# A change to a kernel

A Trainium2 kernel in raw Bass. Each change is traced through the code before it is run; then its result is given, and at the end why.

## The inputs

From the reference program:

~~~python
kernel_name = 'mk_decoder_postln_d1_seqx_r4_000eb5'
~~~

The reference program's inputs, by name, type and shape:

~~~text
x: float32 [1, 2048, 256]
ctx_1024: float32 [1, 1601, 256]
L0_attn_Wq: float32 [256, 512]
L0_attn_Wk: float32 [256, 512]
L0_attn_Wv: float32 [256, 512]
L0_attn_Wo: float32 [512, 256]
L0_attn_bo: float32 [256]
L0_xattn_Wq: float32 [256, 256]
L0_xattn_bq: float32 [256]
L0_xattn_Wk: float32 [256, 256]
L0_xattn_bk: float32 [256]
L0_xattn_Wv: float32 [256, 256]
L0_xattn_bv: float32 [256]
L0_xattn_Wo: float32 [256, 256]
L0_xattn_bo: float32 [256]
L0_ffn_gate_w: float32 [16, 256]
L0_ffn_w1: float32 [16, 128, 256]
L0_ffn_w3: float32 [16, 128, 256]
L0_ffn_w2: float32 [16, 256, 128]
L0_ffn_sw1: float32 [128, 256]
L0_ffn_sw3: float32 [128, 256]
L0_ffn_sw2: float32 [256, 128]
~~~

## The kernel

This version passes the check below. Parts that the changes do not touch are left out, as marked.

~~~python
from contextlib import ExitStack
import concourse.bass as bass
from concourse import mybir
F32 = mybir.dt.float32
BF16 = mybir.dt.bfloat16
F32R = mybir.dt.float32r
I32 = mybir.dt.int32
U32 = mybir.dt.uint32
ALU = mybir.AluOpType
ACT = mybir.ActivationFunctionType
X = mybir.AxisListType.X
XY = mybir.AxisListType.XY
P = 128
SEQ, DIM = 2048, 256
KEYS = 1601
TILES = SEQ // P
CHUNK = 512
CHUNKS = SEQ // CHUNK
TPC = CHUNK // P
DK = DIM // P
# ... lines 21 to 24 left out
C_HEADS, C_DH = 16, 16
C_SCALE = C_DH ** -0.5
GROUP = 4
GROUPS = C_HEADS // GROUP
KT = -(-KEYS // P)
LASTK = KEYS - (KT - 1) * P
VW = P // GROUP
SPLIT = 3
LEVELS = 2
SROWS = SPLIT * C_DH
MROW = P // 2 - 1
Q_LEVEL = (0, 1, 0)
K_LEVEL = (0, 0, 1)
SIDES = 2
HALF = P // SIDES
PAIRS = GROUP // SIDES
# ... lines 41 to 44 left out
PER_STEP = UNITS // KT
LEAD = KT + 2
FRONT = TILES + 8
# ... lines 48 to 54 stand in the diff
MOVE_NUM_AT = 3
INVERT_AT = 6
MOVE_DEN_AT = 7
DEN = CHUNK * GROUP // P
EXPERTS, HID, TOPK = 16, 128, 4
# ... lines 60 to 67 left out
STAGE_TILES = tuple(TPC * STAGE_OF.count(s) for s in range(STAGES))
STAGE_FIRST = tuple(TPC * STAGE_OF.index(s) for s in range(STAGES))
STAGE_HALF = tuple(n // 2 for n in STAGE_TILES)
# ... lines 71 to 109 left out
def krows(kt):
    return P if kt < KT - 1 else LASTK
def buffer(G):
    return (G + 1) % GROUPS
assert SLOT_TILES <= LISTED <= P and X_SLOTS % Y_SIGNALS == 0 and Y_SLOTS % Y_SIGNALS == 0
assert len(WORK) == TILES + SLOT_TILES and KNOWN_OWNERS % EXPERT_LOAD == 0
assert LASTK > 0 and REST * TPC <= CHUNK and UNITS == PER_STEP * KT
def decoder_layer(nc, a, out):
    with ExitStack() as ctx:
        def sb(name, shape, dt=F32):
            return ctx.enter_context(nc.sbuf_tensor(name, shape, dt))
        def sem(name):
            return ctx.enter_context(nc.semaphore(name))
        kparts_d = nc.dram_tensor("kparts_d", (LEVELS, DIM, KEYS), F32).ap()
        qparts_d = nc.dram_tensor("qparts_d", (LEVELS, DIM, SEQ), F32).ap()
# ... lines 125 to 128 left out
        zeros_d = nc.dram_tensor("zeros_d", (P, TILES * EXPERTS), F32).ap()
# ... lines 130 to 136 left out
        x_sb = x_rows[:, :, 0:DIM]
# ... lines 138 to 156 left out
        bo_row, bv_row, boc_row = rows[:, 0, :], rows[:, 1, :], rows[:, 2, :]
# ... lines 158 to 168 left out
        before = sb("before", [P, P], F32R)
# ... lines 170 to 174 left out
        which = sb("which", [P, TILES, TOPK])
        as_written = ExitStack()
        KW, VALS = C_HEADS // SIDES * KEYS, KT * C_HEADS * VW
        region1 = as_written.enter_context(nc.sbuf_tensor("region1", [P, KW + VALS], F32))
# ... lines 179 to 193 left out
        in_key_product.enter_context(nc.sbuf_tensor("place_of_ekT_and_xk", [P, EK_XK], F32))
        xT_part = in_key_product.enter_context(nc.sbuf_tensor("xT_part", [P, LEVELS, DK, SEQ], F32R))
        wk_part = in_key_product.enter_context(nc.sbuf_tensor("wk_part", [P, LEVELS, DK, S_HID], F32R))
        in_key_product.enter_context(nc.sbuf_tensor(
            "rest_of_region1", [P, KW + VALS - EK_XK - LEVELS * DK * (SEQ + S_HID)], F32))
        x_part = in_key_product.enter_context(nc.sbuf_tensor("x_part", [P, LEVELS, TILES, DIM], F32R))
        in_key_product.close()
        in_context = ExitStack()
        in_context.enter_context(nc.sbuf_tensor("place_of_ekT_and_xk_still", [P, EK_XK], F32))
        ek_part = in_context.enter_context(nc.sbuf_tensor("ek_part", [P, LEVELS, EK_RING, CHUNK], F32R))
        in_context.close()
        for_experts = ExitStack()
        w_all = for_experts.enter_context(
            nc.sbuf_tensor("w_all", [P, (EXPERTS + W_GAP) * W_PARTS, DIM], F32))
# ... lines 208 to 211 left out
        kstack = sb("kstack", [P, C_HEADS // SIDES, KEYS], F32R)
        sb("place_of_vals_and_prob", [P, VALS + 3 * GROUP * CHUNK])
# ... lines 214 to 217 left out
        wq_part = in_attention.enter_context(nc.sbuf_tensor("wq_part", [P, LEVELS, DK, S_HID], F32R))
        xq_part = in_attention.enter_context(nc.sbuf_tensor("xq_part", [P, LEVELS, XQ_RING, DK, P], F32R))
# ... lines 220 to 257 left out
        def sems(*names):
            return [sem(n) for n in names]
        ld_xT = sems(*(f"ld_xT{n}" for n in range(CHUNKS)))
        ld_wk, ld_w, ld_x, ld_ctx, ld_bias, idle_ready = sems("ld_wk", "ld_w", "ld_x", "ld_ctx", "ld_bias", "idle_ready")
        (consts_ready, zeros_ready, x_biased, kT_ready, kmax_ready, k_exp, xk_ready, xk_copied, ekT_ready,
         ek_copied, ctx_ready, ctx_copied, fold_ready, fold_copied) = sems(
            "consts_ready", "zeros_ready", "x_biased", "kT_ready", "kmax_ready", "k_exp", "xk_ready",
            "xk_copied", "ekT_ready", "ek_copied", "ctx_ready", "ctx_copied", "fold_ready", "fold_copied")
        rounded, key_split, x_split, ek_split = sems("rounded", "key_split", "x_split", "ek_split")
# ... lines 267 to 273 stand in the diff
            "b_var", "b_rstd", "x1_ready", "x1T_ready", "x1T_copied", "qp_ready", "qf_copied", "q_split")
        q_written = sems(*(f"q_written{f}" for f in range(DK)))
        q_stacked = sems(*(f"q_stacked{g}" for g in range(GROUPS)))
        (max_scores, max_read, neg_ready, max_stacked, ring_full, ring_read,
         pv_done, num_copied, num_moved, den_in, attn_ready, den_ready, den_written, den_moved, last_attn_ready, max_written, co_ready, co_read, c_var,
         c_rstd, x2_ready) = sems(
# ... lines 280 to 282 left out
        gate_centred, gate_exp, zero_ready, chosen_ready, slots_ready, order_ready, order_written, order_in = sems(
            "gate_centred", "gate_exp", "zero_ready", "chosen_ready", "slots_ready", "order_ready", "order_written",
            "order_in")
        cleared_rows, sorted_cleared, x1_biased = sems("cleared_rows", "sorted_cleared", "x1_biased")
        scattered = [sems(f"scattered{s}a", f"scattered{s}b") for s in range(STAGES)]
        ld_we = sems(*(f"ld_we{n}" for n in range(EXPERTS // 4)))
        ld_ws = sem("ld_ws")
        ld_in = sems(*(f"ld_in{n}" for n in range(X_SIGNALS)))
        y_stored = sems(*(f"y_stored{n}" for n in range(Y_SIGNALS)))
        ld_given = sems(*(f"ld_given{n}" for n in range(G_SLOTS)))
        x2T_ready, x2T_copied, logits_ready, logits_copied, rank_ready, rank_copied = sems(
            "x2T_ready", "x2T_copied", "logits_ready", "logits_copied", "rank_ready",
            "rank_copied")
        (xT_ready, xT_copied, h_ready, tanh_ready, silu_ready, act_ready, actT_ready, actT_copied,
         y_done, y_copied, shared_added, combined, d_var, d_rstd, out_ready, out_written) = sems(
# ... lines 298 to 300 left out
        num_turned, rows_divided, attn_turned, half_attn_ready = sems(
# ... lines 302 to 305 left out
        STEPS = CHUNKS * GROUPS * KT
        CHUNK_STEPS = GROUPS * KT
        def units_until(step):
            return min(CHUNKS * GROUPS * UNITS, PER_STEP * (step + 1 + LEAD))
        EXTRA = {}
        PROJ_AT = (12, 15, 18, 21)
        for c in range(CHUNKS - 1):
# ... lines 313 to 320 left out
            for at, what, which_one in jobs:
                assert first + at not in EXTRA
# ... lines 323 to 328 left out
        LAST_GROUP = KT * (CHUNKS * GROUPS - 1)
        WIDE_FROM = STEP_SLOT[LAST_GROUP]
        WIDE_RING = tuple((WIDE_FROM + k) % 3 for k in range(3)) + (4, 5, 6, 7)
        assert units_until(LAST_GROUP - 3) == CHUNKS * GROUPS * UNITS
# ... lines 333 to 340 left out
            return slot(step, GROUP)
        def unit_bank(u):
# ... lines 343 to 352 stand in the diff
        def units_at(i):
            return [2 * (i - FIRST_UNIT_AT) + n for n in range(2)] if i >= FIRST_UNIT_AT else [None, None]
        LAST = {1: (("proj", 0), ("proj", 1)), 6: (("x2T", 0), ("x2T", 1)), 7: (("logits", 0),), 11: (("rank", 0),)}
        IN_TURN = []
        for i in range(-AHEAD, len(WORK) + BEHIND):
            IN_TURN.extend(LAST.get(i, ()))
            if i + AHEAD < len(WORK):
                IN_TURN.append(("tile", i + AHEAD))
        def turn_bank(what, k):
            return bank(4 + IN_TURN.index((what, k)) % 2)
        def shared_until(i):
            return sum(kind == "shared" for kind, _ in WORK[:i])
        def experts_until(i):
            return sum(kind == "expert" for kind, _ in WORK[:i])
# ... lines 367 to 369 left out
        for i, t in COMBINE_AT.items():
# ... lines 371 to 375 left out
            else:
                i = len(WORK) - TILES + t
                assert WORK[i] == ("shared", t)
# ... lines 379 to 388 left out
        assert sum(len(rows) for rows in SORT_AT.values()) == GATE_FIRST * TOPK and max(SORT_AT) < STEPS
        LOADS_AT = {}
        for G, places in ((13, ((4, 0), (5, 1), (10, 2), (11, 3))),
                          (14, ((4, 4), (5, 5), (6, 6), (8, 7), (10, 12), (11, 13), (12, 14))),
                          (15, ((1, 15), (4, 8), (5, 9), (8, 10), (9, 11)))):
            for kt, e in places:
                LOADS_AT[KT * G + kt] = e
# ... lines 396 to 400 left out
        def unit(u):
            G, v = divmod(u, UNITS)
            if v >= TPC * PAIRS * MAIN:
                return G, v - TPC * PAIRS * MAIN, None, MAIN
# ... lines 405 to 411 stand in the diff
                                kparts_d[K_LEVEL[b], f * P:(f + 1) * P, :].rearrange("(h s d) n -> s d h n", s=SIDES, d=C_DH)[side]
                                ).then_inc((k_stacked, k_rest)[f], 16)
        @block.sync
        def _(sp):
# ... lines 416 to 420 left out
            sp.dma_start(x_sb[:, :, :], a["x"].rearrange("(t p) n -> p t n", p=P)).then_inc(ld_x, 16)
# ... lines 422 to 425 left out
            for row, name in ((bo_row, "L0_attn_bo"), (bv_row, "L0_xattn_bv"), (boc_row, "L0_xattn_bo")):
                sp.dma_start(row[:, :], a[name].rearrange("(a n) -> a n", a=1).broadcast_to([P, DIM])).then_inc(ld_bias, 16)
            sp.dma_start(bq_c[:, :], a["bq2"]).then_inc(ld_bias, 16)
            sp.dma_start(bk_c[:, :], a["bk2"]).then_inc(ld_bias, 16)
            for k in range(DK):
                sp.dma_start(gate_wT[:, k, :], a["gateT"][k * P:(k + 1) * P, :]).then_inc(ld_bias, 16)
            sp.wait_ge(zero_ready, 3)
            sp.dma_start(ones_d, ones[:, :].bitcast(F32)).then_inc(ones_written, 16)
            sp.dma_start(zeros_d, zero_gate[:, :, :].rearrange("p t e -> p (t e)")).then_inc(zeros_written, 16)
# ... lines 435 to 456 stand in the diff
                    sp.dma_start(qstack[HALF * side + SROWS:HALF * side + MROW, first:last, :, :].bitcast(F32)
# ... lines 458 to 463 stand in the diff
                if G == GROUPS - 1:
                    for f in range(DK):
                        sp.wait_ge(q_written[f], 16 * CHUNKS)
                    clear_queries(buffer(G), buffer(G) + 1)
                if G >= 4:
                    sp.wait_ge(ring_full, emptied(KT * (G - 3) - 1, GROUP - 1))
                for b in range(SPLIT):
                    for side in range(SIDES):
                        row = HALF * side + C_DH * b
                        sp.dma_start(
                            qstack[row:row + C_DH, buffer(G), :, :].bitcast(F32),
                            qparts_d[Q_LEVEL[b], g * GROUP * C_DH:(g + 1) * GROUP * C_DH, c * CHUNK:(c + 1) * CHUNK
                                     ].rearrange("(h s d) n -> s d h n", s=SIDES, d=C_DH)[side]
                        ).then_inc(q_stacked[g], 16)
            def stack_max(G):
                sp.wait_ge(neg_ready, G + 1)
                if G >= 2:
                    sp.wait_ge(max_stacked, 16 * SIDES * (G - 1))
                sp.dma_start(max_d[G % 2].rearrange("w (a q) -> a w q", q=VW), negT[:, G % 2, :]).then_inc(max_written, 16)
                sp.wait_ge(max_written, 16 * (G + 1))
                for side in range(SIDES):
                    row = HALF * side + MROW
                    sp.dma_start(
                        qstack[row:row + 1, buffer(G), :, :].bitcast(F32).rearrange("o p n -> o (p n)"),
                        max_d[G % 2].rearrange("(o s w) n -> o s (w n)", o=2, s=SIDES)[0:1, side]).then_inc(max_stacked, 16)
            def move_num(G):
                c, g = divmod(G, GROUPS)
                k, first = divmod(g * GROUP * C_DH, P)
# ... lines 492 to 496 left out
                sp.dma_start(den[:, G % 2, :], numT[C_DH:P:VW, :].rearrange("h (r n) -> h r n", n=DEN)
                             ).then_inc(den_in, 16)
                for h in range(GROUP):
                    sp.dma_start(num_c[first + C_DH * h:first + C_DH * (h + 1), k, :],
                                 numT[VW * h:VW * h + C_DH, :]).then_inc(num_moved, 16)
# ... lines 502 to 507 left out
            def spread_den(G):
                k, first = divmod(G % GROUPS * GROUP * C_DH, P)
                sp.wait_ge(den_written, 16 * (G + 1))
                sp.dma_start(den_c[first:first + GROUP * C_DH, k, :],
                             den_d[G % 2].rearrange("h (o n) -> h o n", o=1).broadcast_to([GROUP, C_DH, CHUNK])
# ... lines 513 to 525 left out
            def load_expert(e):
                place = W_PARTS * (e if e < BELOW else e + W_GAP)
                for n, name in enumerate(("w1T", "w3T")):
# ... lines 529 to 531 left out
            def load_shared():
                for n, name in enumerate(("sw1T", "sw3T")):
# ... lines 534 to 552 left out
            def all_sorted(stage):
                for half in range(2):
                    sp.wait_ge(scattered[stage][half], 16 * TOPK * STAGE_HALF[stage])
# ... lines 556 to 587 left out
            for s in range(STEPS):
# ... lines 589 to 602 left out
                if s == KT + 6:
# ... lines 604 to 608 left out
                if s in LOADS_AT:
                    e = LOADS_AT[s]
                    if e < BELOW:
                        sp.wait_ge(ring_full, emptied(KT * G - 1, GROUP - 1))
                    else:
                        sp.wait_ge(pv_done, KT * (CHUNKS * GROUPS - 2))
# ... lines 615 to 617 left out
            for i in range(-X_AHEAD, len(WORK) + BEHIND):
# ... lines 619 to 624 left out
                for t in NORMED_AT.get(i - 1, ()):
# ... lines 626 to 635 left out
        def _(pool):
# ... lines 637 to 641 left out
            pool.memset(context, 0.0).then_inc(zeros_ready, 1)
# ... lines 643 to 662 left out
            for t in range(0, TILES, TPC):
                some = slice(t, t + TPC)
# ... lines 665 to 682 stand in the diff
                pool.tensor_tensor(rstd[:, at:at + w], var_eps[:, at:at + w], half_neg[:, 0:w],
                                   ALU.pow).then_inc(done, 1)
            def mark(stage, half, j):
                n = STAGE_HALF[stage]
                at = STAGE_FIRST[stage] + half * n
                if j >= 1:
                    pool.wait_ge(scattered[stage][half], 16 * j * n)
# ... lines 690 to 692 left out
            def scatter(stage, half, t, j):
                row = last_rows[:, j, t - GATE_FIRST, :] if stage == STAGES - 1 else x_rows[:, t, :]
                pool.indirect_dma_start(out=sorted_d[:, :],
                                        out_offset=bass.IndirectOffsetOnAxis(ap=slots[:, t, j:j + 1], axis=0),
                                        in_=row, in_offset=None).then_inc(scattered[stage][half], 16)
# ... lines 698 to 701 left out
            def copy_last_rows(j):
                pool.wait_ge(x2_ready, TILES)
                link(pool.tensor_copy(last_rows[:, j, :, 0:DIM], x_sb[:, GATE_FIRST:TILES, :]))
            def sort_row(stage, j, t):
                half, first = divmod(t, STAGE_HALF[stage])
# ... lines 707 to 709 left out
                if first == 0 and stage < STAGES - 1:
                    mark(stage, half, j)
                scatter(stage, half, STAGE_FIRST[stage] + t, j)
# ... lines 713 to 738 left out
            def add_value_bias(t):
                r = krows(t)
                pool.wait_ge(vc_copied, t + 1)
                pool.tensor_tensor(vals[0:r, :, t, :, 0:C_DH], vals[0:r, :, t, :, 0:C_DH],
                                   bv_row[0:r, :].rearrange("p (g h d) -> p g h d", g=GROUPS, h=GROUP),
                                   ALU.add).then_inc(vals_ready, 1)
            def split_query_tile(t):
                n = t % XQ_RING
# ... lines 747 to 756 stand in the diff
                    pool.tensor_scalar(x_sb[:, t, :], resid[:, t % 2, :], meanvar[:, t % TPC, 0:1],
                                       rstd[:, t % TPC:t % TPC + 1], ALU.subtract, ALU.mult).then_inc(x1_ready, 1)
                for c, f in queries_at(i - 1):
# ... lines 760 to 762 left out
                    half = slice(f * CHUNK, (f + 1) * CHUNK)
                    pool.tensor_tensor(qpart[:, 1, half], qf[:, half], qpart[:, 0, half].bitcast(F32), ALU.subtract).then_inc(q_split, 1)
                t = i - TURN_X - 1
                if 0 <= t < TILES:
                    pool.wait_ge(x1T_ready, t + 1)
# ... lines 768 to 778 stand in the diff
            def divide(c, k):
                pool.wait_ge(den_moved, 16 * (GROUPS * c + GROUPS // DK * (k + 1)))
# ... lines 781 to 784 left out
            def add_attention(c, t):
                at = TPC * c + t
                pool.wait_ge(ring_read, extra_slot("proj", (c, t)) + 1)
                pool.tensor_tensor(x_sb[:, at, :], proj[:, t, :], x_sb[:, at, :], ALU.add).then_inc(co_read, 1)
            def normalise(c):
                pool.wait_ge(c_rstd, c + 1)
                for t in range(TPC):
                    at = TPC * c + t
                    pool.tensor_scalar(x_sb[:, at, :], x_sb[:, at, :], meanvar[:, t, 0:1], rstd[:, t:t + 1],
                                       ALU.subtract, ALU.mult).then_inc(x2_ready, 1)
            for s in range(STEPS):
                c, at = divmod(s, CHUNK_STEPS)
                if at == 2 * KT + 9:
# ... lines 798 to 836 left out
        def _(act):
# ... lines 838 to 855 left out
            act.wait_ge(xk_ready, 1)
            for k in range(DK):
                act.activation(xk[:, k, :], bank(6 + k), ACT.Copy).then_inc(xk_copied, 1)
            act.wait_ge(ld_bias, 16 * 7)
            def copy_keys(f):
                act.wait_ge(kc_ready, f + 1)
                act.activation(kf[:, f, :], psum[:, 4 * f * CHUNK:4 * f * CHUNK + KEYS], ACT.Identity,
                               bias=bk_c[:, f:f + 1]).then_inc(kc_copied, 1)
            def copy_values(t):
                r = krows(t)
                act.wait_ge(vc_ready, t + 1)
                act.activation(vals[0:r, :, t, :, 0:C_DH],
                               bank(vals_bank(t))[0:r, 0:DIM].rearrange("p (g h d) -> p g h d", g=GROUPS, h=GROUP),
                               ACT.Copy).then_inc(vc_copied, 1)
            copy_keys(0)
            for i in range(FRONT):
                if i in STACKED_AT:
                    f = STACKED_AT.index(i)
                    act.wait_ge(k_written, 16 * LEVELS * (f + 1))
                    stack_keys(act, f, 1)
                for c, f in queries_at(i - 1):
                    act.wait_ge(qp_ready, DK * c + f + 1)
                    if c == 0:
                        act.wait_ge(k_written, 16 * LEVELS * DK)
                    else:
                        act.wait_ge(q_split, DK * (c - 1) + f + 1)
                        act.wait_ge(q_written[f], 16 * c)
# ... lines 883 to 892 stand in the diff
                        act.wait_ge(qn_ready, i - 1)
                    for h in range(S_HEADS):
                        head = slice(h * S_DH, (h + 1) * S_DH)
# ... lines 896 to 910 left out
                if 0 <= t < TILES:
                    act.wait_ge(qT_ready, t + 1)
# ... lines 913 to 918 stand in the diff
                    act.wait_ge(den_in, 16 * G)
                    act.wait_ge(num_moved, 16 * GROUP * G)
# ... lines 921 to 931 left out
            def copy_logits(c, half, n):
                act.wait_ge(ring_full, n + 1)
                at = TPC * c + 2 * half
# ... lines 935 to 947 left out
            def copy_attended():
                act.wait_ge(attn_turned, 1)
                act.activation(attnT[HALF:P, DK - 1, :], bank(NUM_BANK)[HALF:P, :], ACT.Copy).then_inc(last_attn_ready, 1)
# ... lines 951 to 1048 left out
        def _(pe):
# ... lines 1050 to 1053 left out
            for f, n in KEY_ORDER:
                if f >= 2 and n == 0:
                    pe.wait_ge(k_exp, f - 1)
                columns = slice(n * CHUNK, (n + 1) * CHUNK)
# ... lines 1058 to 1062 left out
                else:
                    pe.wait_ge(key_split, SPLIT_ORDER.index(n) + 2)
                    for k in range(DK):
                        for m, (w_level, x_level) in enumerate(PARTS):
# ... lines 1067 to 1083 left out
            for t in range(TILES + 2):
# ... lines 1085 to 1092 left out
                if t >= 2:
                    u = t - 2
                    pe.wait_ge(ek_split, u + 1)
                    pe.wait_ge(x_split, u // TPC + 1)
                    for k in range(DK):
                        for m, (x_level, e_level) in enumerate(PARTS):
# ... lines 1099 to 1101 left out
            mm.then_inc(xk_ready, 1)
# ... lines 1103 to 1116 left out
            def query(i):
                if i >= 2:
                    pe.wait_ge(q_exp, i - 1)
                pe.wait_ge(x_split, TILES // TPC + 2 + max(0, i - XQ_RING + 1))
                for k in range(DK):
                    for m, (x_level, w_level) in enumerate(PARTS):
                        mm = pe.matmul(bank(i % 2), xq_part[:, x_level, i % XQ_RING, k, :], wq_part[:, w_level, k, :],
# ... lines 1124 to 1140 stand in the diff
            cross_keys(1, 1).then_inc(kc_ready, 1)
            def max_unit(u):
                G, p, qt, n = unit(u)
                g = G % GROUPS
                if u % UNITS == 0:
# ... lines 1146 to 1154 stand in the diff
                    pe.wait_ge(max_read, u - 1)
                if u == ONE_PAIR:
# ... lines 1157 to 1162 stand in the diff
                tiles = range(TPC) if qt is None else (qt,)
                w = REST if qt is None else CHUNK
                keys = slice(KEYS - REST, KEYS) if qt is None else slice(n * CHUNK, (n + 1) * CHUNK)
                for at, t in enumerate(tiles):
                    for side in range(SIDES):
                        rows_of = slice(HALF * side, HALF * side + MROW)
                        mm = pe.matmul(bank(unit_bank(u) + side)[:, at * w:(at + 1) * w],
                                       qstack[rows_of, buffer(G), p, t * P:(t + 1) * P],
                                       kstack[rows_of, g * PAIRS + p, keys], start=True, stop=True)
                mm.then_inc(max_scores, 1)
            for i in range(FRONT):
# ... lines 1174 to 1176 left out
                if first is not None:
                    max_unit(first)
# ... lines 1179 to 1187 stand in the diff
                                       start=(f == 0), stop=(f == SF - 1))
                    mm.then_inc(y_ready, 1)
                t = i - TURN_X
                if 0 <= t < TILES:
                    pe.wait_ge(x1_ready, t + 1)
                    if t == 0:
                        pe.wait_ge(kc_copied, 2)
                    else:
                        pe.wait_ge(x1T_copied, t)
                    for k in range(DK):
                        mm = pe.transpose(bank(4)[:, k * P:(k + 1) * P], x_sb[:, t, k * P:(k + 1) * P], ident[:, :])
                    mm.then_inc(x1T_ready, 1)
                for t in vals_at(i):
                    value(t)
# ... lines 1202 to 1210 stand in the diff
                                          qnorm[:, t % 2, f * P:(f + 1) * P], ident[:, :])
                    mm.then_inc(qT_ready, 1)
# ... lines 1213 to 1222 left out
            def ring_free(n):
# ... lines 1224 to 1226 left out
                elif k >= 3:
                    pe.wait_ge(max_read, CHUNKS * GROUPS * UNITS)
                elif n >= 3:
                    pe.wait_ge(ring_read, n - 2)
            def scores(s, j):
                G, kt = divmod(s, KT)
                g, r = G % GROUPS, krows(kt)
                n = slot(s, j)
                if kt == 0 and j == 0:
                    pe.wait_ge(max_stacked, 16 * SIDES * (G + 1))
                ring_free(n)
                p, side = divmod(j, SIDES)
                rows = slice(HALF * side, HALF * side + MROW + 1)
                pe.matmul(ring(n)[0:r], kstack[rows, g * PAIRS + p, kt * P:kt * P + r],
                          qstack[rows, buffer(G), p, :], start=True, stop=True).then_inc(ring_full, 1)
            def weigh(s, half):
                G, kt = divmod(s, KT)
                g, r = G % GROUPS, krows(kt)
                q = slice(half * CHUNK // 2, (half + 1) * CHUNK // 2)
                if half == 0:
# ... lines 1247 to 1249 left out
                for j in range(GROUP):
                    mm = pe.matmul(bank(NUM_BANK)[VW * j:VW * (j + 1), q], vals[0:r, g, kt, j, :],
                                   prob[0:r, s % 3, j, q], start=(kt == 0 and half == 0), stop=(kt == KT - 1 and half == 1))
                if half == 1:
                    mm.then_inc(pv_done, 1)
            def weigh_whole(s):
                G, kt = divmod(s, KT)
# ... lines 1257 to 1260 left out
                for j in range(GROUP):
                    mm = pe.matmul(bank(NUM_BANK)[VW * j:VW * (j + 1), :], vals[0:r, g, kt, j, :],
                                   prob[0:r, s % 3, j, :], start=(kt == 0), stop=(kt == KT - 1))
# ... lines 1264 to 1271 left out
            def turn_x2(c, k, n):
                pe.wait_ge(x2_ready, TPC * (c + 1))
                ring_free(n)
                for t in range(TPC):
                    mm = pe.transpose(ring(n)[:, t * P:(t + 1) * P],
                                      x_sb[:, TPC * c + t, k * P:(k + 1) * P], ident[:, :])
                mm.then_inc(ring_full, 1)
            def gate_logits(c, half, n):
                pe.wait_ge(ring_read, extra_slot("x2T", (c, 1)) + 1)
                ring_free(n)
                if c == 0:
                    pe.wait_ge(ld_bias, 16 * 7)
# ... lines 1284 to 1347 left out
            def turn_free(what, k):
# ... lines 1349 to 1358 left out
                elif had == "logits":
                    pe.wait_ge(logits_copied, 1)
                elif had == "rank":
                    pe.wait_ge(rank_copied, 1)
            def turn_rows(i):
# ... lines 1364 to 1368 left out
                else:
                    pe.wait_ge(x2_ready, v + 1)
                    rows = x_sb[:, v, :]
# ... lines 1372 to 1420 left out
            def behind_scores(s):
                what, arg = EXTRA.get(s, (None, None))
# ... lines 1423 to 1425 left out
                elif what == "x2T":
                    turn_x2(*arg, n)
                elif what == "logits":
                    gate_logits(*arg, n)
# ... lines 1430 to 1442 stand in the diff
                    max_unit(u)
                scores(s, 0)
# ... lines 1445 to 1463 left out
            for i in range(-AHEAD, len(WORK) + BEHIND):
                if i == 0:
                    turn_attended()
                for what, k in LAST.get(i, ()):
# ... lines 1468 to 1470 left out
                    elif what == "x2T":
                        last_x2(k)
                    elif what == "logits":
                        last_logits()
                    elif what == "rank":
# ... lines 1476 to 1489 left out
        def _(dve):
# ... lines 1491 to 1496 left out
            def split_xT(n):
                columns = slice(n * CHUNK, (n + 1) * CHUNK)
                dve.wait_ge(rounded, SPLIT_ORDER.index(n) + 2)
# ... lines 1500 to 1505 left out
            for f in range(SF):
                for piece in range(CHUNKS):
                    dve.wait_ge(kT_ready, KEY_ORDER.index((f, piece)) + 1)
# ... lines 1509 to 1521 left out
            dve.wait_ge(zeros_ready, 1)
            for half in (0, S_DH):
                dve.tensor_copy(context[half:half + S_DH, :, half:half + S_DH],
                                bank(4)[half:half + S_DH, :].rearrange("p (f n) -> p f n", f=SF)
                                [:, :, half:half + S_DH]).then_inc(ctx_copied, 1)
# ... lines 1527 to 1531 left out
            def split_keys(f):
                dve.wait_ge(kc_copied, f + 1)
                link(dve.tensor_scalar(kpart[:, 0, f, :], kf[:, f, :], C_SCALE, None, ALU.mult))
# ... lines 1535 to 1541 stand in the diff
            qmax = [small[:, 32 * b:32 * b + S_HEADS] for b in range(2)]
            qsum = [small[:, 32 * b + 8:32 * b + 8 + S_HEADS] for b in range(2)]
# ... lines 1544 to 1546 left out
            def spread(ap):
                return ap.rearrange("p (h o) -> p h o", o=1).broadcast_to([P, S_HEADS, S_DH])
            def read_max(u):
                G, p, qt, n = unit(u)
                dve.wait_ge(max_scores, u + 1)
                both = bank(unit_bank(u), SIDES).rearrange("p (b n) -> p b n", b=SIDES)
# ... lines 1553 to 1558 left out
            for i in range(FRONT):
# ... lines 1560 to 1569 left out
                if 0 <= t < TILES:
                    dve.wait_ge(y_ready, t + 1)
                    dve.wait_ge(x_biased, t + 1)
                    if t >= 2:
                        dve.wait_ge(x1_ready, t - 1)
                    dve.tensor_tensor(resid[:, t % 2, :], bank(3)[:, 0:DIM], x_sb[:, t, :], ALU.add).then_inc(y_read, 1)
                    dve.wait_ge(y_read, t + 1)
                    norm_stats(resid[:, t % 2, :], t % TPC, None, None)
                    dve.tensor_scalar(var_eps[:, t % TPC:t % TPC + 1], meanvar[:, t % TPC, 1:2], EPS, None,
# ... lines 1579 to 1586 stand in the diff
                    link(dve.reciprocal(qrec[i % 2], qsum[i % 2]))
                    if i >= 2:
# ... lines 1589 to 1601 left out
            def divide_before_last():
                k, G = DK - 1, CHUNKS * GROUPS - 1
                dve.memset(attended[:, :, 0:HALF], 0.0)
                dve.wait_ge(den_moved, 16 * G)
                dve.wait_ge(num_moved, 16 * GROUP * G)
                dve.tensor_tensor(attnT[0:HALF, k, :], num_c[0:HALF, k, :], den_c[0:HALF, k, :], ALU.mult
                                  ).then_inc(half_attn_ready, 1)
            def divide_rows():
                by_head = bank(2).rearrange("p (t h w) -> p t h w", t=TPC, h=GROUP)
                dve.wait_ge(num_turned, 1)
                link(dve.reciprocal(share_of[:, :, :], by_head[:, :, :, C_DH]))
                dve.tensor_tensor(attended[:, :, HALF:P].rearrange("p t (h d) -> p t h d", h=GROUP), by_head[:, :, :, 0:C_DH],
                                  share_of[:, :, :].rearrange("p t (h o) -> p t h o", o=1).broadcast_to([P, TPC, GROUP, C_DH]),
                                  ALU.mult).then_inc(rows_divided, 1)
            def add_attention(c, t):
                at = TPC * c + t
                dve.wait_ge(ring_read, extra_slot("proj", (c, t)) + 1)
                dve.tensor_tensor(x_sb[:, at, :], proj[:, t, :], x_sb[:, at, :], ALU.add).then_inc(co_read, 1)
            def add_last_attention(pair):
                at = GATE_FIRST + PAIR * pair
                dve.wait_ge(co_ready, pair + 1)
                dve.tensor_tensor(x_sb[:, at:at + PAIR, :], turn_bank("proj", pair).rearrange("p (t n) -> p t n", t=PAIR),
                                  x_sb[:, at:at + PAIR, :], ALU.add).then_inc(co_read, 1)
            def attended_stats(c, t):
                at = TPC * c + t
                dve.wait_ge(co_read, GATE_FIRST + t // PAIR + 1 if c == CHUNKS - 1 else at + 1)
                norm_stats(x_sb[:, at, :], t, None, None)
            def normalise(c, rsig, done):
                dve.wait_ge(rsig, c + 1)
                for t in range(TPC):
                    dve.tensor_scalar(x_sb[:, TPC * c + t, :], x_sb[:, TPC * c + t, :], meanvar[:, t, 0:1],
# ... lines 1633 to 1635 left out
            def wide(ap, n):
                return ap.rearrange("p (t o) -> p t o", o=1).broadcast_to([P, n, EXPERTS])
# ... lines 1638 to 1873 left out
            def add_given(t):
                n = t % G_SLOTS
                half = TOPK // 2
# ... lines 1877 to 2048 left out
~~~

## The check

Each version is built for the chip and then run in the instruction-level simulator with its race detector on. The run must end, and the outputs must be finite and agree with the reference within bounds. A version can fail by a data race, a semaphore race, a deadlock, NaN or inf, wrong values, a read of memory that it has not written, or a refusal by the build. The simulator fills memory that was never written with NaN and refuses most reads of bytes that still belong to an earlier tile.

## Change 1, to the kernel above

~~~diff
--- before.py
+++ after.py
@@ -48,7 +48,9 @@
 TURN_Q, ATTEND, TURN_X = 1, 3, 5
 QUERIES_AT = 9
 FIRST_UNIT_AT = 13
-STACKED_AT = (3, 16)
+STACKED_AT = (5, 16)
+KEYS_SPLIT_AT = (1, 3)
+KEY_PLACES = C_HEADS // SIDES
 UNITS_IN_LOOP = 2 * (FRONT - FIRST_UNIT_AT)
 ONE_PAIR = 6
 STACK_MAX_AT = 11
@@ -267,7 +269,7 @@
         kc_ready, kc_copied, k_split, k_written, k_stacked, vc_ready, vc_copied, vals_ready, ones_written = sems(
             "kc_ready", "kc_copied", "k_split", "k_written", "k_stacked", "vc_ready", "vc_copied", "vals_ready",
             "ones_written")
-        zeros_written, k_cleared, q_cleared, k_rest = sems("zeros_written", "k_cleared", "q_cleared", "k_rest")
+        zeros_written, keys_cleared, q_cleared, k_rest = sems("zeros_written", "keys_cleared", "q_cleared", "k_rest")
         (q_ready, q_max, q_exp, qn_ready, qT_ready, qT_copied, y_ready, y_read, b_var, b_rstd,
          x1_ready, x1T_ready, x1T_copied, qp_ready, qf_copied, q_split) = sems(
             "q_ready", "q_max", "q_exp", "qn_ready", "qT_ready", "qT_copied", "y_ready", "y_read",
@@ -343,10 +345,14 @@
             if u < ONE_PAIR:
                 return 6
             return (0 if u < UNITS else 4, 6)[u % 2]
+        VALUES_AT = {17: (0,), 18: (1,), 19: (2, 3), 20: (4, 5), 23: (6, 7)}
+        VALUES_BEHIND_LOOP = range(8, KT)
+        VALUES_CLEARED_AT = 3
+        assert sorted(sum(VALUES_AT.values(), ()) + tuple(VALUES_BEHIND_LOOP)) == list(range(KT))
         def vals_bank(t):
-            return (2 if t < 5 else 6) + t % 2
+            return 2 if t < 2 else 2 + t % 2
         def vals_at(i):
-            return [t for t in (2 * i + 1, 2 * i + 2) if t < KT]
+            return VALUES_AT.get(i, ())
         def queries_at(i):
             c, f = divmod(i - QUERIES_AT, TPC)
             return [(c, f)] if 0 <= c < CHUNKS and f < DK else []
@@ -405,7 +411,8 @@
             qt, rest = divmod(v, PAIRS * MAIN)
             return (G, rest // MAIN, qt, rest % MAIN)
         def stack_keys(queue, f, side):
-            half = slice(C_HEADS // SIDES // DK * f, C_HEADS // SIDES // DK * (f + 1))
+            half = slice(KEY_PLACES // DK * f, KEY_PLACES // DK * (f + 1))
+            queue.wait_ge(keys_cleared, 1 + KEY_PLACES // DK * f)
             for b in range(SPLIT):
                 row = HALF * side + C_DH * b
                 queue.dma_start(kstack[row:row + C_DH, half, :].bitcast(F32),
@@ -435,22 +442,20 @@
             sp.wait_ge(ones_written, 16)
             sp.wait_ge(zeros_written, 16)
             sp.wait_ge(ctx_ready, 1)
-            def clear_keys():
+            def ones_in_keys():
+                sp.wait_ge(keys_cleared, 1 + KEY_PLACES // DK)
                 for side in range(SIDES):
                     row = HALF * side + MROW
                     sp.dma_start(kstack[row:row + 1, :, :].bitcast(F32).rearrange("o h n -> o (h n)"),
                                  ones_d.rearrange("(o a) b -> o (a b)", o=1)[:, 0:KW]).then_inc(k_stacked, 16)
-                    sp.dma_start(kstack[HALF * side + SROWS:HALF * side + MROW, :, :].bitcast(F32).rearrange("r h n -> r (h n)"),
-                                 zeros_d.rearrange("(o a) b -> o (a b)", o=1)[:, 0:KW].broadcast_to([MROW - SROWS, KW])
-                                 ).then_inc(k_cleared, 16)
             for f in range(DK):
                 sp.wait_ge(k_split, f + 1)
                 for k in range(LEVELS):
                     sp.dma_start(kparts_d[k, f * P:(f + 1) * P, :], kpart[:, k, f].bitcast(F32)).then_inc(k_written, 16)
-                sp.wait_ge(k_written, 16 * LEVELS * (f + 1))
                 if f == 0:
+                    sp.wait_ge(k_written, 16 * LEVELS)
                     stack_keys(sp, f, 0)
-                    clear_keys()
+                    ones_in_keys()
             def clear_queries(first, last):
                 n = (last - first) * PAIRS * CHUNK
                 for side in range(SIDES):
@@ -458,6 +463,7 @@
                                  .rearrange("r b p n -> r (b p n)"),
                                  zeros_d.rearrange("(o a) b -> o (a b)", o=1)[:, 0:n].broadcast_to([MROW - SROWS, n])
                                  ).then_inc(q_cleared, 16)
+            sp.wait_ge(k_written, 16 * LEVELS * DK)
             clear_queries(1, GROUPS)
             def stack_queries(G):
                 c, g = divmod(G, GROUPS)
@@ -665,18 +671,18 @@
                 link(pool.tensor_copy(x_part[:, 0, some, :], x_sb[:, some, :]))
                 pool.tensor_tensor(x_part[:, 1, some, :], x_sb[:, some, :], x_part[:, 0, some, :].bitcast(F32),
                                    ALU.subtract).then_inc(x_split, 1)
+            pool.wait_ge(ld_bias, 16 * 7)
+            pool.wait_ge(x_split, TILES // TPC)
+            for t in range(TILES):
+                pool.tensor_tensor(x_sb[:, t, :], x_sb[:, t, :], bo_row[:, :], ALU.add).then_inc(x_biased, 1)
             pool.wait_ge(rounded, ROUNDED_Q)
             pool.tensor_tensor(wq_part[:, 1, :, :], wq_s, wq_part[:, 0, :, :].bitcast(F32), ALU.subtract).then_inc(x_split, 1)
             pool.wait_ge(rounded, ROUNDED_Q + 1)
             pool.tensor_tensor(xq_part[:, 1, :, :, :], xT[:, :, 0:XQ_RING * P].rearrange("p k (t n) -> p t k n", t=XQ_RING),
                                xq_part[:, 0, :, :, :].bitcast(F32), ALU.subtract).then_inc(x_split, 1)
-            pool.wait_ge(ld_bias, 16 * 7)
-            pool.wait_ge(xk_ready, 1)
             pool.wait_ge(ctx_ready, 1)
             link(pool.memset(negmax[:, :, :], 0.0))
-            pool.memset(region1[:, KW:KW + VALS].rearrange("p (n w) -> p n w", w=VW)[:, :, C_DH:VW], 1.0).then_inc(zeros_ready, 1)
-            for t in range(TILES):
-                pool.tensor_tensor(x_sb[:, t, :], x_sb[:, t, :], bo_row[:, :], ALU.add).then_inc(x_biased, 1)
+            pool.memset(kstack[:, 0:KEY_PLACES // DK, :].bitcast(F32), 0.0).then_inc(keys_cleared, 1)
             def inverse_deviation(var, done, t, w):
                 pool.wait_ge(var, t + 1)
                 at = t % TPC if w == 1 else 0
@@ -747,10 +753,15 @@
                 pool.wait_ge(rounded, ROUNDED_Q + 2 + t - XQ_RING)
                 pool.tensor_tensor(xq_part[:, 1, n, :, :], xT[:, :, t * P:(t + 1) * P], xq_part[:, 0, n, :, :].bitcast(F32),
                                    ALU.subtract).then_inc(x_split, 1)
-            pool.wait_ge(zeros_ready, 2)
             for i in range(FRONT):
                 if XQ_RING <= i + 1 < TILES:
                     split_query_tile(i + 1)
+                if i < KEY_PLACES // DK:
+                    pool.memset(kstack[:, KEY_PLACES // DK + i, :].bitcast(F32), 0.0).then_inc(keys_cleared, 1)
+                if i == VALUES_CLEARED_AT:
+                    pool.memset(region1[:, KW:KW + VALS].rearrange("p (n w) -> p n w", w=VW)[:, :, C_DH:VW], 1.0
+                                ).then_inc(zeros_ready, 1)
+                    pool.wait_ge(zeros_ready, 2)
                 t = i - 4
                 if 0 <= t < TILES:
                     pool.wait_ge(b_rstd, t + 1)
@@ -768,11 +779,13 @@
                     pool.tensor_tensor(x_sb[:, t, :], x_sb[:, t, :], boc_row[:, :], ALU.add).then_inc(x1_biased, 1)
                 if 0 <= i - 3 < TILES:
                     inverse_deviation(b_var, b_rstd, i - 3, 1)
-                for t in (2 * i, 2 * i + 1):
-                    if t < KT:
-                        add_value_bias(t)
+                for t in vals_at(i - 1):
+                    add_value_bias(t)
+            for t in vals_at(FRONT - 1):
+                add_value_bias(t)
+            for t in VALUES_BEHIND_LOOP:
+                add_value_bias(t)
             pool.wait_ge(qf_copied, 2 * DK * CHUNKS)
-            pool.wait_ge(vc_copied, KT)
             link(pool.memset(x_in[:, :, :], 0.0))
             pool.iota(x_in[:, :, DIM:DIM + 1].bitcast(I32).rearrange("p t o -> p (t o)"), pattern=[[P, X_SLOTS]],
                       base=SEQ * TOPK, channel_multiplier=1).then_inc(cleared_rows, 2)
@@ -883,10 +896,6 @@
                     half = slice(f * CHUNK, (f + 1) * CHUNK)
                     act.activation(qpart[:, 0, half], bank(5), ACT.Identity, bias=bq_c[:, f:f + 1]).then_inc(qf_copied, 1)
                     act.activation(qf[:, half], bank(5), ACT.Identity, bias=bq_c[:, f:f + 1]).then_inc(qf_copied, 1)
-                if i == 0:
-                    copy_values(0)
-                for t in vals_at(i):
-                    copy_values(t)
                 if i < TILES:
                     act.wait_ge(q_max, i + 1)
                     if i >= 2:
@@ -913,6 +922,10 @@
                     if t >= 2:
                         act.wait_ge(y_ready, t - 1)
                     act.activation(qsT[:, t % 2, :], bank(2), ACT.Copy).then_inc(qT_copied, 1)
+                for t in vals_at(i):
+                    copy_values(t)
+            for t in VALUES_BEHIND_LOOP:
+                copy_values(t)
             def copy_num(G):
                 act.wait_ge(pv_done, KT * (G + 1))
                 if G >= 1:
@@ -1124,17 +1137,20 @@
                                        start=(k == 0 and m == 0), stop=(k == DK - 1 and m == len(PARTS) - 1))
                 mm.then_inc(q_ready, 1)
             def value(t):
-                if t >= 2:
+                if t == 0:
+                    pe.wait_ge(qT_copied, TILES)
+                elif t <= 2:
+                    pe.wait_ge(vc_copied, t)
+                else:
                     pe.wait_ge(vc_copied, t - 1)
-                if t == 5:
-                    pe.wait_ge(kc_copied, 2)
+                if t == 3:
+                    pe.wait_ge(y_read, TILES)
                 r = krows(t)
                 for k in range(DK):
                     mm = pe.matmul(bank(vals_bank(t))[0:r, 0:DIM], ctxT[:, k, t * P:t * P + r], wv_c[:, k, :],
                                    start=(k == 0), stop=(k == DK - 1))
                 mm.then_inc(vc_ready, 1)
             pe.wait_ge(kc_copied, 1)
-            value(0)
             query(0)
             pe.wait_ge(fold_copied, 1)
             cross_keys(1, 0)
@@ -1146,9 +1162,9 @@
                     pe.wait_ge(q_stacked[g], 16 * SPLIT * SIDES * (G // GROUPS + 1))
                     pe.wait_ge(q_cleared, 16 * SIDES * (1 if G < GROUPS - 1 else 2))
                 if u == 0:
-                    pe.wait_ge(vc_copied, KT)
+                    pe.wait_ge(kc_copied, 2)
                     pe.wait_ge(k_stacked, 16 * (SPLIT + 1) * SIDES)
-                    pe.wait_ge(k_cleared, 16 * SIDES)
+                    pe.wait_ge(keys_cleared, 1)
                 elif u < ONE_PAIR:
                     pe.wait_ge(max_read, u)
                 else:
@@ -1157,6 +1173,7 @@
                     pe.wait_ge(q_exp, TILES)
                 if u == GROUPS // DK * UNITS:
                     pe.wait_ge(k_rest, 16 * SPLIT * SIDES)
+                    pe.wait_ge(keys_cleared, 1 + KEY_PLACES // DK)
                 if u == UNITS:
                     pe.wait_ge(x1T_copied, TILES)
                     pe.wait_ge(qf_copied, 2 * DK * CHUNKS)
@@ -1179,9 +1196,7 @@
                 t = i - ATTEND
                 if 0 <= t < TILES:
                     pe.wait_ge(qT_copied, t + 1)
-                    if t == 0:
-                        pe.wait_ge(vc_copied, 4)
-                    else:
+                    if t >= 1:
                         pe.wait_ge(y_read, t)
                     for f in range(SF):
                         mm = pe.matmul(bank(3)[:, 0:DIM], qsT[:, t % 2, f * P:(f + 1) * P], fold[:, f, :],
@@ -1202,9 +1217,7 @@
                 t = i - TURN_Q
                 if 0 <= t < TILES:
                     pe.wait_ge(qn_ready, t + 1)
-                    if t == 0:
-                        pe.wait_ge(vc_copied, 5)
-                    else:
+                    if t >= 1:
                         pe.wait_ge(qT_copied, t)
                     for f in range(SF):
                         mm = pe.transpose(bank(2)[:, f * P:(f + 1) * P],
@@ -1430,13 +1443,17 @@
                 elif what == "rank":
                     ring_free(n)
                     ranks(arg[1], ring(n)).then_inc(ring_full, 1)
-            for u in range(UNITS_IN_LOOP, units_until(-1)):
+            for n, u in enumerate(range(UNITS_IN_LOOP, units_until(-1))):
                 max_unit(u)
-            pe.wait_ge(vals_ready, KT)
+                if n < len(VALUES_BEHIND_LOOP):
+                    value(VALUES_BEHIND_LOOP[n])
+            pe.wait_ge(vc_copied, KT)
             pe.wait_ge(y_read, TILES)
             pe.wait_ge(max_read, UNITS)
             for s in range(LAST_GROUP):
                 units = list(range(units_until(s - 1), units_until(s)))
+                if s == 2:
+                    pe.wait_ge(vals_ready, KT)
                 if s >= 2:
                     weigh(s - 2, 0)
                 for u in units[0:1]:
@@ -1535,7 +1552,6 @@
                 dve.scalar_tensor_tensor(out=kpart[:, 1, f, :], in0=kf[:, f, :], scalar=C_SCALE,
                                          in1=kpart[:, 0, f, :].bitcast(F32), op0=ALU.mult,
                                          op1=ALU.subtract).then_inc(k_split, 1)
-            split_keys(0)
             def norm_stats(r, at, last, signal):
                 link(dve.bn_stats(stats[:, at, :], r))
                 link(dve.bn_aggr(meanvar[:, at, :], stats[:, at, :]))
@@ -1579,8 +1595,8 @@
                                       ALU.add).then_inc(b_var, 1)
                 if second is not None:
                     read_max(second)
-                if i == 3:
-                    split_keys(1)
+                if i in KEYS_SPLIT_AT:
+                    split_keys(KEYS_SPLIT_AT.index(i))
                 if i < TILES:
                     dve.wait_ge(q_exp, i + 1)
                     link(dve.tensor_reduce(qsum[i % 2], heads(qexp[:, i % 2, :]), X, ALU.add))
~~~

### Trace

1. The hunks in order.
- Constants: `STACKED_AT` 3→5; `KEYS_SPLIT_AT=(1,3)`; `KEY_PLACES=8`.
- `k_cleared` becomes `keys_cleared`.
- `VALUES_AT`, `VALUES_BEHIND_LOOP`=8..12, `vals_bank` now only banks 2 and 3, new `vals_at`.
- `stack_keys` gains a wait on `keys_cleared`.
- SP: zero DMAs into `kstack` removed; `ones_in_keys`; the f=1 wait on `k_written` moves down to `clear_queries`.
- Pool: `x_sb` bias moved up; a memset of `kstack` places 0-3 before the loop, 4-7 inside it; the `vals` ones memset at i=3; new value-bias order.
- Act: `copy_values` moved to the end of each trip and behind the loop.
- PE: `value` waits, `max_unit` waits, ATTEND and TURN_Q first waits, values behind the loop, `vals_ready` moved to s=2.
- DVE: `split_keys(0)` moved to i=1.

2. Names and counts. C_HEADS=16, SIDES=2, DK=2, so KEY_PLACES//DK=4. KT=13, FRONT=24. VALUES_AT sums to 0..7 and the tail is 8..12, so the assert holds. UNITS=PER_STEP*KT=26, UNITS_IN_LOOP=22, units_until(-1)=2*15=30. Eight units (22..29) lie behind the loop, enough to carry all five values.

3. Clearing of `kstack`. Pool increments to 1 after places 0:4, then 2, 3, 4, 5 at i=0..3 for places 4, 5, 6, 7. `stack_keys` f=0 waits 1 and writes places 0:4; f=1 waits 1+4=5 and writes 4:8. The ones row over all eight places waits 5. The memset covers every partition, so rows 48..62 of each side are zero and each data DMA lands afterwards. PE at u=0 waits `keys_cleared` 1 for g=0 places 0,1; G=1 uses 2,3; at u=2*26 it waits 5 and `k_rest` 96. Nothing reads a place before it is written.

4. Does the new memset trample an older occupant? `kstack` overlies ekT, xk and parts of `xT_part` and `ek_part`. PE reads these in the key, ekT, xk and context products. Pool waits `ctx_ready` 1, which PE signals once those are done, matmuls completing in program order. The memset and DMA writers of the later contents follow. The dropped `xk_ready` is implied: the context product needs xk, made by Act after `xk_ready`.

5. `k_stacked` at u=0: SP f=0 gives 3, Act gives 3, ones give 2, so 8*16=128, equal to 16*(3+1)*2. No partial count can meet it, so the sharing of one semaphore is harmless.

6. Early bias of `x_sb`. The question is who still wants unbiased x. The printed reader is the `x_part` split on Pool; `pool.wait_ge(x_split, TILES // TPC)` needs all 4, so those reads ended. PE's xk product reads `x_part`. `ld_bias` 16*7 matches 3+2+2 DMAs. The wq and xq splits follow and still take `x_split` to 5 and 6 in the same order.

7. `k_written`. For f=0 SP waits 32 before stacking and before the f=1 DMAs; Act at i=5 waits 32, so only the f=0 pair can meet it. For f=1 the 64 wait stands before `clear_queries`, before anything printed on SP uses those rows. Act f=1 at i=16 waits 64.

8. Does SP's stall in `ones_in_keys` close a cycle? It needs Pool's trip 3 memset. Pool trips 0..3 before that point wait on query splitting (`rounded`), and `inverse_deviation` 0 comes later in trip 3. DVE needs only `kc_copied` at i=1 and 3. SP then takes `k_split` 2. Act at i=10 waits `k_written` 64, reachable. No cycle.

9. PSUM banks 2 and 3, first trips. TURN_Q t=0 at i=1 writes bank 2 and ATTEND t=0 at i=3 bank 3; values no longer sit there, and `kc_copied` 1 has freed banks 0-3. Later tiles keep `qT_copied` t and `y_read` t.

10. The values. value(0) at i=17 goes to bank 2 after `qT_copied` 16; the last transpose was at i=16. value(1) waits `vc_copied` 1, value(2) waits 2, all bank 2. value(3) on bank 3 waits `vc_copied` 2 and `y_read` 16. value(4) waits 3, so value(2) has left bank 2; value(5) waits 4; value(12) waits 11, so value(10) is out. Act's read and PE's write never share a bank.

11. Units. u=0..5 use banks 6,7, where f=1 keys stood; `kc_copied` 2 replaces `vc_copied` KT, and values are not in 6,7 any more. u≥6 alternates 0,1 with 6,7 after `q_exp` 16; from u=26, banks 4,5 after `x1T_copied` and `qf_copied`. Disjoint from 2,3.

12. Deadlock in the middle, i=17..20. Act at the end of 17 waits `vc_ready` 1; PE reaches it after `x1_ready` 13, from Pool's trip 16, which needs no value. PE at i=19 needs `y_read` 16; DVE's tile 15 needs `x1_ready` 14 from Pool's trip 17, before Pool's first value bias at trip 18. Pool at 20 waits `vc_copied` 4 from Act 19, and PE's `x1_ready` 16 came from Pool's trip 19. It advances.

13. Tail. Act copies 6,7 at i=23, then 8..12. PE's unit 22 waits `max_read` 21, value(8) waits `vc_copied` 7, u=26 waits `qf_copied` 16, all met inside Act's loop. Pool takes vals_at(23) then 8..12, ascending. Its dropped `vc_copied` KT before the `x_in` memset is covered by `add_value_bias(12)`, which waits 13.

14. Ones in `vals`. Written at Pool's trip 3 on columns 16:32, with `zeros_ready` 2 waited on Pool; the copies touch 0:16. PE's `vals_ready` 13 at s=2 precedes `weigh(0, 0)`, the first read. Ring use of bank 2 follows `vc_copied` KT.

15. Operands: a Pool memset to SBUF through an F32 view of an F32R tensor. Element alignment holds and PSUM is not touched. Whether the build objects to an unrounded writer feeding an fp32r matmul, the Trainium skill does not say. The lines placing `kf`, `kpart`, ctxT and `x_in` are left out, and so is whatever else might have leaned on early values.

16. Weighing up: every changed count and bank handover closes. The riskiest new access is the memset of `kstack` over the old product operands, closed by `pool.wait_ge(ctx_ready, 1)` and, towards the data DMAs, by `queue.wait_ge(keys_cleared, ...)`. The forecast is a pass, with some doubt left for the hidden placements and the fp32r writer.

Verdict before the run: it passes the check (chance of passing: 77 in 100).

### Result

The version passed the check. It also gave the right result on a Trainium2 chip.

## Why change 1 passed

A near version failed with a data race:

~~~text
RaceCondition: Single-core race (core 0)
WRITE(kstack) without proper synchronization with prior op WRITE(kstack) which is Pool instruction #50, but this WRITE is only synchronized with Pool instructions through #49. The current op is SDMA packets on HWDGE queue of SP (qSPDynamicHW) engines 0 (#27 on engine 0).
Prior Instruction I-1482 :  PL Memset out=[dt.float32@kstack_set+6404:[[12808, 128], [1, 1601]]] mode=Const constant=0  update:S[keys_cleared]++1
[cut]
~~~

From that version to this one:

~~~diff
--- before.py
+++ after.py
@@ -444,4 +444,5 @@
             sp.wait_ge(ctx_ready, 1)
             def ones_in_keys():
+                sp.wait_ge(keys_cleared, 1 + KEY_PLACES // DK)
                 for side in range(SIDES):
                     row = HALF * side + MROW
~~~

The weakest place is the ones row. `ones_in_keys` writes `kstack[row:row + 1, :, :]`, all eight places. The Pool engine zeroes the same bytes in five memsets: places 0 to 3 before its loop, then 4, 5, 6 and 7 in trips 0 to 3. `sp.wait_ge(keys_cleared, 1 + KEY_PLACES // DK)` waits for 5, the last of them, so each one lands after its zero.

The near version lacked that line. SP had only the wait inside `stack_keys(sp, 0, 0)`, which is for 1. The message says the same: the write is ordered with Pool only through #49, while #50 is the memset at offset 6404 = 4*1601, place 4, the first memset inside the loop. The current op is an SP queue DMA; it is likely the ones DMA, since the f=0 stacking writes only places 0 to 3. A late memset could have wiped the ones in row `MROW`; that outcome was not run.

The deciding rule comes from the code and the message: a DMA over bytes cleared by several compute instructions of one engine must be ordered after the last one it overlaps, here by a wait for its count. The data DMAs keep it too: f=0 waits for 1 and f=1 for 5. The zeroing in turn follows the products that used the region, through `pool.wait_ge(ctx_ready, 1)`.

The trace in hindsight. The forecast was right. Step 3 decided it, with "The ones row over all eight places waits 5"; the near version's message bears out that exact wait. Step 8 is false in "DVE needs only `kc_copied` at i=1 and 3": to reach trip 3 DVE must also pass `dve.wait_ge(q_exp, i + 1)` up to 3. No cycle follows, as the pass shows. Step 13 is false in "all met inside Act's loop": `max_read` 21 belongs to `read_max`, which is defined in the DVE block, so unit 22 waits on DVE and not on Act. The pass shows that this wait is met too. Step 4 leaned on left-out lines for the context product's order, and steps 6 and 15 left unseen readers and placements open. The pass settles that the build accepts the memset through the F32 view and that the checker finds no conflict there; the chip run gave the right result.

To carry over. When one clear is split into several signalled pieces, check for each later DMA which pieces its destination overlaps, and that it is ordered after all of them, here by a wait for the count of the last, above all where one row spans every piece.
